# A change to a kernel

A Trainium2 kernel in raw Bass. Each change is traced through the code before it is run; then its result is given, and at the end why.

## The inputs

From the reference program:

~~~python
kernel_name = 'mk_cond_seq_d4_seqx_r4_2608f1'
~~~

The reference program's inputs, by name, type and shape:

~~~text
x: float32 [32, 64, 256]
cond_1024: float32 [32, 256]
mask_BxS_bf0: bool [32, 64]
L0_cond_w_adaln1: float32 [512, 256]
L0_cond_b_adaln1: float32 [512]
L0_cond_w_adaln2: float32 [512, 256]
L0_cond_b_adaln2: float32 [512]
L0_cond_wq: float32 [256, 256]
L0_cond_bq: float32 [256]
L0_cond_wk: float32 [256, 256]
L0_cond_bk: float32 [256]
L0_cond_wv: float32 [256, 256]
L0_cond_bv: float32 [256]
L0_cond_wo: float32 [256, 256]
L0_cond_bo: float32 [256]
L0_cond_w1: float32 [1024, 256]
L0_cond_b1: float32 [1024]
L0_cond_w2: float32 [256, 1024]
L0_cond_b2: float32 [256]
L1_cond_norm1_w: float32 [256]
L1_cond_norm1_b: float32 [256]
L1_cond_norm2_w: float32 [256]
L1_cond_norm2_b: float32 [256]
L1_cond_adaln1_W: float32 [256, 768]
L1_cond_adaln1_b: float32 [768]
L1_cond_adaln2_W: float32 [256, 768]
L1_cond_adaln2_b: float32 [768]
L1_cond_in_proj_W: float32 [256, 1024]
L1_cond_conv_w: float32 [512, 1, 4]
L1_cond_conv_b: float32 [512]
L1_cond_x_proj_W: float32 [512, 80]
L1_cond_dt_proj_W: float32 [16, 512]
L1_cond_dt_proj_b: float32 [512]
L1_cond_A_log: float32 [512, 32]
L1_cond_Dp: float32 [512]
L1_cond_out_proj_W: float32 [512, 256]
L1_cond_w1: float32 [256, 384]
L1_cond_w2: float32 [256, 384]
L1_cond_w3: float32 [384, 256]
L2_cond_Wqkv: float32 [256, 768]
L2_cond_Wproj: float32 [256, 256]
L2_cond_bproj: float32 [256]
L2_cond_W1: float32 [256, 1024]
L2_cond_b1: float32 [1024]
L2_cond_W2: float32 [1024, 256]
L2_cond_b2: float32 [256]
L2_cond_g1: float32 [256]
L2_cond_be1: float32 [256]
L2_cond_g2: float32 [256]
L2_cond_be2: float32 [256]
L2_cond_Wada: float32 [256, 1536]
L2_cond_bada: float32 [1536]
L3_cond_adaln_mamba_w: float32 [256, 768]
L3_cond_adaln_mamba_b: float32 [768]
L3_cond_adaln_mlp_w: float32 [256, 768]
L3_cond_adaln_mlp_b: float32 [768]
L3_cond_mlp_w1: float32 [256, 512]
L3_cond_mlp_w2: float32 [256, 512]
L3_cond_mlp_w3: float32 [512, 256]
L3_cond_fwd_in_w: float32 [256, 1024]
L3_cond_fwd_xproj_w: float32 [512, 640]
L3_cond_fwd_dt_bias: float32 [512]
L3_cond_fwd_A_log: float32 [512, 64]
L3_cond_fwd_D: float32 [512]
L3_cond_fwd_out_w: float32 [512, 256]
L3_cond_bwd_in_w: float32 [256, 1024]
L3_cond_bwd_xproj_w: float32 [512, 640]
L3_cond_bwd_dt_bias: float32 [512]
L3_cond_bwd_A_log: float32 [512, 64]
L3_cond_bwd_D: float32 [512]
L3_cond_bwd_out_w: float32 [512, 256]
~~~

## The kernel

This version passes the check below. Parts that the changes do not touch are left out, as marked.

~~~python
from contextlib import ExitStack
import numpy as np
import concourse.bass as bass
from concourse import mybir
P = 128
D = 256
KC = D // P
BATCH, SEQ = 32, 64
TOKENS = BATCH * SEQ
T = 512
NBLK = TOKENS // T
BB = T // SEQ
PAIRS = BB // 2
TT = T // P
HEADS, HD = 16, 16
HPC = P // HD
MLP = 1024
# ... lines 18 to 27 stand in the diff
EPS = 1e-5
VECTORS = [
    ("L0_cond_b_adaln1", 4), ("L0_cond_b_adaln2", 4), ("L0_cond_bq", 2), ("L0_cond_bk", 2),
# ... lines 31 to 45 left out
SITES = [
    dict(w="L0_cond_w_adaln1", at=0, b="L0_cond_b_adaln1", scale=0, shift=2, gate=None, norm=None, silu=False),
    dict(w="L0_cond_w_adaln2", at=0, b="L0_cond_b_adaln2", scale=0, shift=2, gate=None, norm=None, silu=False),
# ... lines 49 to 65 left out
MAMBA = {
# ... lines 67 to 108 left out
def mamba_steps(cfg):
    pe, act, dve = [], [], []
    for d in range(2):
# ... lines 112 to 123 left out
        pe += [f"dt{d}_{j}" for j in range(DC)] + [f"C{d}", f"B{d}", f"dtx{d}"]
        act += [f"soft{d}_0", f"soft{d}_1", f"B{d}", f"dtx{d}"]
        dve += [f"relu{d}_0", f"relu{d}_1", f"dtx{d}_0", f"relu{d}_2", f"relu{d}_3", f"C{d}", f"dtx{d}_1", f"dtxt{d}"]
        dve += [f"y{d}_{j}" for j in Y_ORDER]
# ... lines 128 to 139 left out
        pe += [f"gate{j}", f"up{j}"]
        act += [f"silu{j}"]
        dve += [f"glu{j}"]
# ... lines 143 to 153 stand in the diff
    ds = bass.ds
    ctx = ExitStack()
    with ctx:
# ... lines 157 to 168 left out
        IDENT = sb("ident", [P, P])
        MEAN = sb("mean_weights", [P, P])
        HMASK = sb("head_mask", [P, HPC])
        CAUSAL = sb("causal_add", [P, SEQ])
        KEYADD = sb("key_mask_add", [P, BATCH // 2, SEQ])
# ... lines 174 to 176 left out
        WA = sb("weights_a", [P, 6144])
        WC = sb("weights_c", [P, 15360])
        WORK = sb("work", [P, 21504])
        PS = ctx.enter_context(nc.psum_tensor("psum", [P, 8, T], f32))
        def region(base, at, *dims):
            n = int(np.prod(dims))
            v = base[:, at:at + n]
            if len(dims) == 1:
                return v
            names = "abcd"[:len(dims)]
            return v.rearrange(f"p ({' '.join(names)}) -> p {' '.join(names)}",
                               **{k: s for k, s in zip(names[1:], dims[1:])})
        H = H1 = sb("normed1", [P, KC, T])
        H2 = region(WORK, 0, KC, T)
        Q = region(WORK, 1024, KC, T)
        KF = region(WORK, 2048, KC, T)
        KBD = region(WORK, 3072, 2, KC, 2, HPC * SEQ)
        VBD = WORK[:, 7168:9216].rearrange("p (b h r d) -> p b h r d", b=BB, h=HEADS // 2, r=2)
        S = region(WORK, 14336, PAIRS, HEADS, SEQ)
        PT = region(WORK, 11264, 2, HEADS // 2, P)
        AO = region(WORK, 13312, KC, T)
        G = region(WORK, 14336, MLP // P, T)
        XC_A = region(WORK, 18432, KC, T)
        SQ_A = region(WORK, 19456, KC, T)
        RSTD_A = region(WORK, 20480, T)
        LN_A = (XC_A, SQ_A, RSTD_A)
        NEXT_A = (region(WORK, 3072, KC, T), region(WORK, 4096, KC, T), region(WORK, 5120, T))
        TMP_A = region(WORK, 20992, T)
        Z = region(WORK, 1024, DC, T)
# ... lines 206 to 228 stand in the diff
        sm = sb("row_sum", [P, PAIRS, HEADS])
        inverse = sb("row_inverse", [P, PAIRS, HEADS])
        WQKVO = region(WA, 0, KC, 4 * D)
        W1A, W2A = region(WA, 2048, KC, MLP), region(WA, 4096, MLP // P, D)
        W1 = dict(inp=region(WC, 0, KC, 2 * DI), rank=region(WC, 2048, DC, 16), B=region(WC, 2112, DC, 32),
                  C=region(WC, 2240, DC, 32),
                  dt=region(WC, 2624, 1, 512), out=region(WC, 3136, DC, D))
        WM1 = dict(w1=region(WC, 4160, KC, 384), w2=region(WC, 4928, KC, 384), w3=region(WC, 5696, 3, D))
        W3 = [dict(inp=region(WC, o, KC, 2 * DI), dt=region(WC, o + 2048, DC, DI), B=region(WC, o + 4096, DC, 64),
                   C=region(WC, o + 4352, DC, 64),
                   out=region(WC, o + 5120, DC, D)) for o in (0, 6144)]
        WM3 = dict(w1=region(WC, 12288, KC, 512), w2=region(WC, 13312, KC, 512), w3=region(WC, 14336, 4, D))
        ADA, at = {}, 0
        for s in SITES:
            if s["w"] not in ADA:
                n = a[s["w"]].shape[1]
                ADA[s["w"]] = region(WC, at, KC, n)
# ... lines 246 to 262 left out
            lists = attention_steps() if l in ATTN else mamba_steps(MAMBA[l])
            steps.append({e: Steps(sem(f"{e}_steps{l}"), n)
                          for e, n in zip(("pe", "act", "dve", "pool"), lists)})
# ... lines 266 to 281 stand in the diff
        @block.sync
        def _(sp):
            def load(dst, src, s):
                sp.dma_start(dst, src).then_inc(s, 16)
# ... lines 286 to 290 left out
            load(IDENT[:, :], a["ident"], dma_small)
            load(HMASK[:, :], a["head_mask"], dma_small)
            mask = a["mask"].rearrange("(p r) m -> r p m", r=2)
            for r in range(2):
                load(KEYU8[64 * r:64 * r + 64, :, :],
                     mask[r].unsqueeze(0).broadcast_to([64, BATCH // 2, SEQ]), dma_small)
# ... lines 297 to 305 left out
            sp.wait_ge(rank_zeroed, 1)
# ... lines 307 to 309 left out
            load(W1["B"], xp[:, :, 16:48], dma_w[1])
# ... lines 311 to 315 left out
            sp.wait_ge(steps[0]["dve"].semaphore, steps[0]["dve"].before(NBLK))
# ... lines 317 to 320 left out
            def spread_c(l, b, d):
                N, ss = MAMBA[l]["states"], scan_sems[l]
                r = b * 2 + d
                sp.wait_ge(steps[l]["dve"].semaphore, steps[l]["dve"].count(b, f"C{d}"))
                sp.dma_start(c_rows[d, 0:N, :], CROW[0:N, :]).then_inc(crow_out[l], 16)
# ... lines 326 to 332 stand in the diff
            with sp.Fori(0, NBLK) as b:
                for d in range(2):
                    spread_c(1, b, d)
            sp.wait_ge(steps[1]["dve"].semaphore, steps[1]["dve"].before(NBLK))
            for w, pre in zip(W3, ("fwd_", "bwd_")):
                xp = a[f"L3_cond_{pre}xproj_w"].rearrange(kp, p=P)
                load(w["inp"], a[f"L3_cond_{pre}in_w"].rearrange(kp, p=P), dma_w[3])
                load(w["dt"], xp[:, :, 0:DI], dma_w[3])
                load(w["B"], xp[:, :, DI:DI + 64], dma_w[3])
                load(w["C"], xp[:, :, DI + 64:DI + 128], dma_w[3])
# ... lines 343 to 345 left out
            with sp.Fori(0, NBLK) as b:
                for d in range(2):
                    spread_c(3, b, d)
                sp.wait_ge(steps[3]["dve"].semaphore, steps[3]["dve"].count(b, "end1"))
                sp.dma_start(out.rearrange(kp, p=P)[:, :, ds(b * T, T)], X[:, :, ds(b * T, T)]).then_inc(dma_out, 16)
            sp.wait_ge(dma_out, 16 * NBLK)
        NW = [6, 9, 4, 2 * 5 + 3]
        @block.tensor
        def _(pe):
            pe.wait_ge(dma_cond, 16 * 2)
            pe.wait_ge(cond_silu_ready, 1)
            for i, s in enumerate(SITES):
                pe.wait_ge(dma_ada[s["w"]], 16)
                for kind, first in enumerate((s["scale"], s["shift"], s["gate"])):
                    if first is None:
                        continue
                    for c in range(KC):
                        o = (kind * KC + c) * BATCH
                        for k in range(KC):
                            last = nc.tensor.matmul(
                                PS[:, i, o:o + BATCH], ADA[s["w"]][:, k, (first + c) * P:(first + c + 1) * P],
# ... lines 367 to 370 left out
            pe.wait_ge(dma_x, 16 * NBLK)
            for l in range(4):
                st = steps[l]
# ... lines 374 to 380 stand in the diff
                    pe.wait_ge(mods_ready, 1)
                else:
                    pe.wait_ge(steps[l - 1]["dve"].semaphore, steps[l - 1]["dve"].before(NBLK))
# ... lines 384 to 395 left out
                with pe.Fori(0, NBLK) as b:
                    def after(engine, name):
                        pe.wait_ge(st[engine].semaphore, st[engine].count(b, name))
                    pe.wait_ge(st["dve"].semaphore, st["dve"].previous(b, "next_h"))
                    def next_mean(bank):
                        nxt = ((b + 1) % NBLK) * T
                        average(bank, [X[:, k, ds(nxt, T)] for k in range(KC)], mine.sem("next_mean"))
                    def norms(bank, next_bank, ready):
                        after("act", "next_square")
                        average(next_bank + 1, [NEXT[1][:, k, :] for k in range(KC)], mine.sem("next_var"))
                        average(bank, [X[:, k, ds(b * T, T)] for k in range(KC)], mine.sem("ln2_mean"),
# ... lines 407 to 502 left out
                    cfg, ss = MAMBA[l], scan_sems[l]
                    N = cfg["states"]
# ... lines 505 to 511 left out
                    for d in range(2):
# ... lines 513 to 539 left out
                        linear(f"C{d}", PS[0:N, 1, :], [w["C"][:, k, :] for k in range(DC)], xs, DC)
                        for t in range(TT):
                            for k in range(DC):
                                last = nc.tensor.matmul(PS[:, 0, t * N:(t + 1) * N],
                                                        XS[:, k, t * P:(t + 1) * P], w["B"][:, k, :],
                                                        start=(k == 0), stop=(k == DC - 1))
                        last.then_inc(mine.sem(f"B{d}"), 1)
                        after("act", f"B{d}")
                        after("dve", f"C{d}")
                        for j in range(DC):
                            if j % 2 == 0:
                                after("dve", f"dtx{d}_{j // 2}")
                            for t in range(TT):
                                last = nc.tensor.transpose(PS[:, t, j * P:(j + 1) * P],
# ... lines 554 to 602 stand in the diff
                        elif not cfg["conv"]:
                            project_in(1, range(DC))
                        if d == 1 or not cfg["conv"]:
                            last = [None] * KC
                            for k in Y_ORDER:
                                after("dve", f"y{d}_{k}")
                                for c in range(KC):
                                    last[c] = nc.tensor.matmul(PS[:, 2 + 2 * d + c, :], w["out"][:, k, c * P:(c + 1) * P],
                                                               HB[:, k, :], start=(k == Y_ORDER[0]),
                                                               stop=(k == Y_ORDER[-1]))
# ... lines 613 to 629 left out
        def _(act):
# ... lines 631 to 643 left out
            for l in range(4):
                st = steps[l]
                mine = st["act"]
# ... lines 647 to 653 stand in the diff
                def rsqrt(bank, rstd, done):
                    f(rstd, PS[:, bank, :], ACT.Ln, bias=EPSC[:, 0:1])
                    act.drain()
                    f(rstd, rstd, ACT.Exp, scale=-0.5).then_inc(done, 1)
# ... lines 658 to 666 left out
                with act.Fori(0, NBLK) as b:
                    def after(engine, name):
                        act.wait_ge(st[engine].semaphore, st[engine].count(b, name))
# ... lines 670 to 679 left out
                    if l in ATTN:
# ... lines 681 to 699 left out
                        for p in range(PAIRS):
# ... lines 701 to 705 left out
                            f(PT[:, p % 2, :, :], PS[:, 4:6, :].rearrange("p a (h n) -> p (a h) n", n=P),
                              ACT.Copy).then_inc(mine.sem(f"pt{p}"), 1)
# ... lines 708 to 719 left out
                    cfg, ss = MAMBA[l], scan_sems[l]
                    N = cfg["states"]
                    for d in range(2):
# ... lines 723 to 726 left out
                        if d == 0 or not cfg["conv"]:
                            if d == 1:
                                after("dve", f"y0_{Y_ORDER[-1]}")
                            for j in range(2 * DC):
# ... lines 731 to 733 left out
                                elif cfg["conv"]:
                                    f(XPRE[:, j, :], PS[:, 4 + j, :], ACT.Copy).then_inc(mine.sem(f"in{d}_{j}"), 1)
                                else:
                                    f(XS[:, j, :], PS[:, 4 + j, :], ACT.Silu).then_inc(mine.sem(f"in{d}_{j}"), 1)
                        if cfg["conv"]:
# ... lines 739 to 745 left out
                            f(DTR[0:16, :], PS[0:16, 3, :], ACT.Copy).then_inc(mine.sem(f"rank{d}"), 1)
                        tables(EXP_LN)
                        for h in range(2):
# ... lines 749 to 752 left out
                            act.drain()
                            f(SOFT[:, two, :], SOFT[:, two, :], ACT.Exp, scale=-1.0)
                            act.drain()
                            f(SOFT[:, two, :], SOFT[:, two, :], ACT.Ln,
                              bias=ONEC[:, 0:1]).then_inc(mine.sem(f"soft{d}_{h}"), 1)
                        after("pe", f"B{d}")
                        f(BT[:, :, 0:N], PS[:, 0, 0:TT * N].rearrange("p (t n) -> p t n", t=TT),
                          ACT.Copy).then_inc(mine.sem(f"B{d}"), 1)
                        runc = (b * 2 + d) * (N * DC) + CREDIT
                        lo = 1 - d
                        def decay_of(n, j):
                            act.wait_ge(ss["state_ready"], runc + n * DC + (j + 1 - DC))
                            seqs = DA[:, j, :].rearrange("p (b s) -> p b s", s=SEQ)
# ... lines 766 to 798 stand in the diff
                        after("pe", f"gate{j}")
                        f(SG[:, j, :], PS[:, 2 * j, :], ACT.Silu).then_inc(mine.sem(f"silu{j}"), 1)
        @block.vector
        def _(dve):
# ... lines 803 to 807 left out
            for i, s in enumerate(SITES):
                dve.wait_ge(mods_psum, i + 1)
                for kind, first in ((SHIFT, s["shift"]), (GATE, s["gate"]), (SCALE, s["scale"])):
                    if first is None:
                        continue
                    c = VCOL[s["b"]] + first
                    v.tensor_tensor(MOD[:, i, kind, :, :],
                                    PS[:, i, kind * KC * BATCH:(kind + 1) * KC * BATCH].rearrange(
                                        "p (c n) -> p c n", c=KC),
                                    VEC[:, c:c + KC].unsqueeze(2).broadcast_to([P, KC, BATCH]), ALU.add)
                dve.drain()
                v.tensor_scalar(MOD[:, i, SCALE, :, :], MOD[:, i, SCALE, :, :], 1.0, None, ALU.add)
                dve.drain()
                if s["norm"]:
                    wcol, bcol = (VEC[:, VCOL[n]:VCOL[n] + KC].unsqueeze(2).broadcast_to([P, KC, BATCH])
                                  for n in s["norm"])
                    product = TMP_A[:, 0:KC * BATCH].rearrange("p (c n) -> p c n", c=KC)
                    v.tensor_tensor(product, MOD[:, i, SCALE, :, :], bcol, ALU.mult)
                    dve.drain()
                    v.tensor_tensor(MOD[:, i, SHIFT, :, :], MOD[:, i, SHIFT, :, :], product, ALU.add)
                    v.tensor_tensor(MOD[:, i, SCALE, :, :], MOD[:, i, SCALE, :, :], wcol, ALU.mult)
                    dve.drain()
            dve.wait_ge(dma_small, 16 * NSMALL)
            v.tensor_scalar(KEYADD[:, :, :], KEYU8[:, :, :], -3e38, 10.0, ALU.mult, ALU.mult).then_inc(const_ready, 1)
            dve.wait_ge(decay_exp, 1)
            v.tensor_scalar(A1[:, :, :], A1[:, :, :], -1.0, None, ALU.mult)
            v.tensor_scalar(A3[:, :, :, :], A3[:, :, :, :], -1.0, None, ALU.mult)
            v.tensor_copy(ZERO[:, :], ZERO[:, :]).then_inc(mods_ready, 1)
            for l in range(4):
# ... lines 837 to 844 stand in the diff
                    return ap.rearrange("p (b s) -> p b s", s=SEQ)
                def modulation(site, kind, c, b):
                    return MOD[:, site, kind, c, ds(b * BB, BB)].unsqueeze(2).broadcast_to([P, BB, SEQ])
                def centre(bank, xc, b, done):
                    for c in range(KC):
                        last = v.tensor_tensor(xc[:, c, :], X[:, c, ds(b * T, T)], PS[:, bank, :], ALU.subtract)
# ... lines 851 to 855 left out
                def scale_norm(site, xc, h, b):
                    for c in range(KC):
                        v.tensor_tensor(seqs(h[:, c, :]), seqs(xc[:, c, :]), modulation(site, SCALE, c, b), ALU.mult)
                def modulate(site, rstd, h, b, done):
                    for c in range(KC):
                        v.tensor_tensor(h[:, c, :], h[:, c, :], rstd, ALU.mult)
                    dve.drain()
                    for c in range(KC):
                        last = v.tensor_tensor(seqs(h[:, c, :]), seqs(h[:, c, :]), modulation(site, SHIFT, c, b),
                                               ALU.add)
# ... lines 866 to 870 left out
                dve.drain()
                dve.wait_ge(ld["pe"].semaphore, ld["pe"].lead("lead_mean"))
                centre(0, LN[0], 0, at_end(ld["dve"], "lead_centred"))
                dve.drain()
                scale_norm(2 * l, LN[0], H1, 0)
                dve.drain()
                dve.wait_ge(ld["act"].semaphore, ld["act"].lead("lead_rstd"))
                modulate(2 * l, LN[2], H1, 0, at_end(ld["dve"], "lead_h"))
                dve.drain()
                dve.sem_inc(mine.semaphore, BASE)
                with dve.Fori(0, NBLK) as b:
                    def after(engine, name):
                        dve.wait_ge(st[engine].semaphore, st[engine].count(b, name))
# ... lines 884 to 888 left out
                    def next_centre(bank):
                        after("pe", "next_mean")
                        centre(bank, NEXT[0], nxt, at_end(mine, "next_centred"))
                        dve.drain()
                        scale_norm(2 * l, NEXT[0], H1, nxt)
                    def norms(bank):
                        after("pe", "ln2_mean")
                        centre(bank, LN[0], b, lambda c: mine.sem(f"ln2_centred{c}"))
                        dve.drain()
# ... lines 898 to 902 left out
                    def residual(name, c, bank, bias, site, tmp):
                        if site is None:
                            v.scalar_tensor_tensor(out=xblk(c), in0=PS[:, bank, :], scalar=bias, in1=xblk(c),
                                                   op0=ALU.add, op1=ALU.add).then_inc(mine.sem(name), 1)
# ... lines 907 to 909 left out
                        dve.drain()
                        v.tensor_tensor(xblk(c), xblk(c), tmp, ALU.add).then_inc(mine.sem(name), 1)
                        dve.drain()
                    if l in ATTN:
                        cfg = ATTN[l]
                        site = lambda i: 2 * l + i if cfg["gated"] else None
                        def sub(p):
                            after("pe", f"score{p}")
                            add = KEYADD[:, ds(b * PAIRS + p, 1), :] if l == 0 else CAUSAL[:, :].unsqueeze(1)
# ... lines 919 to 923 left out
                            dve.drain()
                            v.reduce_max(mx[:, :], s, AX.X)
                            dve.drain()
                            v.tensor_tensor(s, s, mx[:, :].unsqueeze(2).broadcast_to([P, HEADS, SEQ]),
                                            ALU.subtract).then_inc(mine.sem(f"sub{p}"), 1)
                        def normalise(p):
# ... lines 930 to 932 left out
                            dve.drain()
                            v.reciprocal(inverse[:, p, :], sm[:, p, :]).then_inc(mine.sem(f"inverse{p}"), 1)
                        dve.drain()
# ... lines 936 to 948 left out
                        dve.drain()
                        continue
                    cfg, ss = MAMBA[l], scan_sems[l]
                    N = cfg["states"]
                    for d in range(2):
# ... lines 954 to 956 left out
                        if cfg["conv"] and d == 0:
                            for tap in range(3, -1, -1):
                                shift = 3 - tap
                                for j in range(DC):
# ... lines 961 to 967 left out
                                    last = v.scalar_tensor_tensor(
                                        out=dst[:, :, shift:SEQ], in0=src[:, :, 0:SEQ - shift], scalar=wt,
                                        in1=dst[:, :, shift:SEQ], op0=ALU.mult, op1=ALU.add)
                                    if shift == 3:
                                        last.then_inc(mine.sem(f"conv{d}_{j}"), 1)
                                if shift < 3:
                                    dve.drain()
                        for h in range(2):
                            two = slice(2 * h, 2 * h + 2)
                            for j in (2 * h, 2 * h + 1):
                                after("pe", f"dt{d}_{j}")
                                v.tensor_scalar(DT[:, j, :], PS[:, 4 + j, :], vec(dt_bias, j), 0.0,
                                                ALU.add, ALU.max).then_inc(mine.sem(f"relu{d}_{j}"), 1)
                            dve.drain()
                            if h == 1:
                                after("pe", f"C{d}")
                                v.tensor_copy(CROW[0:N, :], PS[0:N, 1, :]).then_inc(mine.sem(f"C{d}"), 1)
                            after("act", f"soft{d}_{h}")
                            v.tensor_tensor(DT[:, two, :], DT[:, two, :], SOFT[:, two, :], ALU.add)
                            dve.drain()
                            v.tensor_tensor(HB[:, two, :], DT[:, two, :], XS[:, two, :],
                                            ALU.mult).then_inc(mine.sem(f"dtx{d}_{h}"), 1)
# ... lines 990 to 1060 stand in the diff
                                last.then_inc(mine.sem(f"y{d}_{j}"), 1)
                        dve.drain()
                        if l == 1 and d == 0:
                            continue
                        if l == 1:
                            for j in range(DC):
                                v.tensor_tensor(HB[:, j, :], HB[:, j, :], YS[:, j, :], ALU.add)
                            dve.drain()
                        for j in Y_ORDER:
                            v.tensor_tensor(HB[:, j, :], HB[:, j, :], Z[:, j, :],
                                            ALU.mult).then_inc(mine.sem(f"y{d}_{j}"), 1)
# ... lines 1072 to 1077 left out
                    for j in range(cfg["hidden"]):
                        after("pe", f"up{j}")
                        after("act", f"silu{j}")
                        v.tensor_tensor(GLU[:, j, :], SG[:, j, :], PS[:, 2 * j + 1, :],
                                        ALU.mult).then_inc(mine.sem(f"glu{j}"), 1)
# ... lines 1083 to 1085 left out
                    dve.drain()
        @block.gpsimd
        def _(pool):
            g = nc.gpsimd
            g.memset(CAUSAL[:, :], 0.0)
            pool.drain()
# ... lines 1092 to 1094 left out
            pool.drain()
            g.memset(VBD, 0.0).then_inc(vbd_zeroed, 1)
            pool.sem_inc(const_ready, 1)
# ... lines 1098 to 1100 left out
            pool.drain()
            pool.sem_inc(rank_zeroed, 1)
            for l in range(4):
                st = steps[l]
                mine = st["pool"]
                pool.sem_inc(mine.semaphore, BASE)
# ... lines 1107 to 1109 left out
                if l in MAMBA:
                    pool.sem_inc(scan_sems[l]["prod_ready"], CREDIT)
                with pool.Fori(0, NBLK) as b:
                    if l in ATTN:
# ... lines 1114 to 1126 left out
                        for p in range(PAIRS):
                            pool.wait_ge(st["dve"].semaphore, st["dve"].count(b, f"inverse{p}"))
                            g.tensor_tensor(S[:, p, :, :], S[:, p, :, :],
                                            inverse[:, p, :].unsqueeze(2).broadcast_to([P, HEADS, SEQ]),
                                            ALU.mult).then_inc(mine.sem(f"norm{p}"), 1)
                        continue
                    cfg, ss = MAMBA[l], scan_sems[l]
                    N = cfg["states"]
                    if cfg["conv"]:
                        for j in range(DC):
# ... lines 1137 to 1141 left out
                            def by_sequence(ap, first, count):
                                return ap.rearrange("p (b s) -> p b s", s=SEQ)[:, :, first:first + count]
                            g.tensor_tensor(by_sequence(total, 0, SEQ), by_sequence(XPRE[:, j, :], 0, SEQ),
                                            weight(3, SEQ), ALU.mult)
                            for shift in (1, 2, 3):
                                count = SEQ - shift
                                g.tensor_tensor(by_sequence(part, 0, count),
                                                by_sequence(XPRE[:, j, :], shift, count),
                                                weight(3 - shift, count), ALU.mult)
                                pool.drain()
                                into = total
                                if shift == 3:
                                    pool.wait_ge(st["dve"].semaphore, st["dve"].count(b, f"conv0_{j}"))
                                    into = XPRE[:, j, :]
                                last = g.tensor_tensor(by_sequence(into, 0, count), by_sequence(total, 0, count),
                                                       by_sequence(part, 0, count), ALU.add)
                                if shift < 3:
                                    pool.drain()
                            last = g.tensor_copy(by_sequence(XPRE[:, j, :], SEQ - 3, 3),
                                                 by_sequence(total, SEQ - 3, 3))
                            last.then_inc(mine.sem(f"conv1_{j}"), 1)
                            pool.drain()
# ... lines 1164 to 1192 stand in the diff
          "L1_cond_A_log", "L1_cond_out_proj_W", "L1_cond_w1", "L1_cond_w2", "L1_cond_w3", "L2_cond_Wqkv",
          "L2_cond_Wproj", "L2_cond_W1", "L2_cond_W2", "L2_cond_Wada", "L3_cond_adaln_mamba_w",
          "L3_cond_adaln_mlp_w", "L3_cond_mlp_w1", "L3_cond_mlp_w2", "L3_cond_mlp_w3", "L3_cond_fwd_in_w",
# ... lines 1196 to 1222 left out
~~~

## The check

Each version is built for the chip and then run in the instruction-level simulator with its race detector on. The run must end, and the outputs must be finite and agree with the reference within bounds. A version can fail by a data race, a semaphore race, a deadlock, NaN or inf, wrong values, a read of memory that it has not written, or a refusal by the build. The simulator fills memory that was never written with NaN and refuses most reads of bytes that still belong to an earlier tile. The race detector takes semaphore waits and drains, with what follows from them, as order. Queue order serves between TensorE's matmuls and transposes, except in the row-tile case below; on another engine it does not order a compute instruction's write after an earlier compute instruction's read, whatever the distance. It also counts as data races, when nothing orders them, two engines on one PSUM bank and 32-partition quadrant, reads included; two matmuls from different row tiles of one tiling mode into one bank and quadrant; and two Pool instructions in which different Q7 cores both read or both write the same 16 partitions, the cores being counted from each operand's start partition. A wait on an engine's compute instruction covers its earlier compute instructions. Most reads of SBUF or PSUM bytes last written under another tensor's name are refused, padding included.

## Change 1, to the kernel above

~~~diff
--- before.py
+++ after.py
@@ -18,10 +18,7 @@
 DI = 512
 DC = DI // P
 UN = 4
-PAIRED = 2
-SINGLE = DC - PAIRED
-VECTOR_PRODUCTS = 1
-Y_ORDER = [*range(PAIRED, DC), *range(PAIRED)]
+Y_ORDER = [*range(DC)]
 ACT_TILES = 3
 BASE = 12
 CREDIT = 16
@@ -143,11 +140,6 @@
     pe += ["down0", "down1"]
     dve += ["end0", "end1"]
     return pe, act, dve, [f"conv1_{j}" for j in range(DC)] if cfg["conv"] else []
-def products(states, run, group, k, j):
-    per_pair = 2 * DC - VECTOR_PRODUCTS
-    assert k % 2 == 0 or j < 0 or j >= VECTOR_PRODUCTS
-    return ((run * (states // 2) + group * (UN // 2)) * per_pair
-            + (k // 2 * per_pair + (k % 2) * (DC - VECTOR_PRODUCTS) + (j + 1) + CREDIT))
 def build(nc, a, out, c_rows):
     f32, u8 = mybir.dt.float32, mybir.dt.uint8
     ALU, ACT, AX = mybir.AluOpType, mybir.ActivationFunctionType, mybir.AxisListType
@@ -206,23 +198,24 @@
         XS = region(WORK, 3072, DC, T)
         DT = region(WORK, 5120, DC, T)
         DTXT = region(WORK, 7168, TT, DI)
-        UT = region(WORK, 9216, 2, TT, DI)
+        DIAG = region(WORK, 9216, 2, TT, P)
         DA = region(WORK, 13312, DC, T)
         HB = region(WORK, 15360, DC, T)
         PR = region(WORK, 17408, DC, T)
+        HSTATE = (HB, region(WORK, 10240, DC, T))
         BT = region(WORK, 19456, TT, 64)
         CROW = WORK[0:64, 19712:20224]
-        CB = {1: region(WC, 11264 + PAIRED * T, 2, 2, T), 3: region(WA, PAIRED * T, 2, 2, T)}
+        CB = {1: region(WC, 11264 + DC * T, 2, 2, T), 3: region(WA, DC * T, 2, 2, T)}
         XC_M, SQ_M = region(WORK, 9216, KC, T), region(WORK, 10240, KC, T)
         RSTD_M, TMP_M = region(WORK, 11264, T), region(WORK, 11776, T)
         LN_M = (XC_M, SQ_M, RSTD_M)
         NEXT_M = (region(WORK, 7168, KC, T), region(WORK, 8192, KC, T), region(WORK, 12288, T))
-        PR2 = {1: region(WC, 11264, PAIRED, T), 3: region(WA, 0, PAIRED, T)}
+        PRODUCT = {1: (PR, region(WC, 11264, DC, T)), 3: (PR, region(WA, 0, DC, T))}
         SOFT = PR
         SG = region(WORK, 13312, 4, T)
         GLU = region(WORK, 15360, 4, T)
         XPRE = region(WC, 6656, DC, T)
-        CONV = region(WC, 11264 + (PAIRED + 4) * T, 2, T)
+        CONV = region(WORK, 12288, 2, T)
         YS = region(WC, 8704, DC, T)
         DTR = region(WC, 10752, T)
         mx = sb("row_max", [P, HEADS])
@@ -266,16 +259,12 @@
         crow_out = {l: sem(f"crow_out{l}") for l in MAMBA}
         c_loaded = {l: [sem(f"c_loaded{l}_slot{s}") for s in range(2)] for l in MAMBA}
         scan_sems = {l: {n: sem(f"{n}{l}") for n in (
-            "scaled_act",
-            "scaled_dve",
+            "diag_ready",
             "input_ready",
             "decay_ready",
             "state_ready",
             "prod_ready",
-            "prod_vector",
             "sum_done",
-            "pair_added",
-            "pair_summed",
         )} for l in MAMBA}
         NSMALL = 7
         block = ctx.enter_context(nc.Block())
@@ -326,7 +315,7 @@
                 with sp.Fori(0, N // UN) as i:
                     sp.wait_ge(crow_out[l], r * 16 + 16)
                     for s in range(2):
-                        sp.wait_ge(ss["pair_summed"], (r * (N // 2) + i * (UN // 2) + s - 1) * PAIRED + CREDIT)
+                        sp.wait_ge(ss["prod_ready"], r * N + i * UN + 2 * s - 2 + CREDIT)
                         sp.dma_start(CB[l][:, s, :, :],
                                      c_rows[d, ds(i * UN + 2 * s, 2), :].unsqueeze(0).broadcast_to([P, 2, T])
                                      ).then_inc(c_loaded[l][s], 16)
@@ -374,7 +363,7 @@
                 mine = st["pe"]
                 pe.sem_inc(mine.semaphore, BASE)
                 if l in MAMBA:
-                    for n in ("input_ready", "sum_done", "pair_summed"):
+                    for n in ("input_ready", "sum_done"):
                         pe.sem_inc(scan_sems[l][n], CREDIT)
                 pe.wait_ge(dma_w[l], 16 * NW[l])
                 if l == 0:
@@ -554,49 +543,42 @@
                                                            HB[:, j, t * P:(t + 1) * P], IDENT[:, :])
                         last.then_inc(mine.sem(f"dtx{d}"), 1)
                         runc = (b * 2 + d) * (N * DC) + CREDIT
-                        run_act = (b * 2 + d) * (N * ACT_TILES) + CREDIT
-                        run_dve = (b * 2 + d) * (N * (TT - ACT_TILES)) + CREDIT
-                        run_pair = (b * 2 + d) * (N // 2 * PAIRED) + CREDIT
-                        def transpose_input(n, j, parity):
+                        run = (b * 2 + d) * N + CREDIT
+                        def scan_input(n, j, parity):
                             if j == 0:
-                                pe.wait_ge(ss["scaled_act"], run_act + (n + 1) * ACT_TILES)
-                                pe.wait_ge(ss["scaled_dve"], run_dve + (n + 1) * (TT - ACT_TILES))
+                                pe.wait_ge(ss["diag_ready"], run + n + 1)
                             pe.wait_ge(ss["state_ready"], runc + n * DC + (j + 1 - DC))
                             for t in range(TT):
-                                last = nc.tensor.transpose(PS[:, 4 + j, t * P:(t + 1) * P],
-                                                           UT[:, parity, t, j * P:(j + 1) * P], IDENT[:, :])
+                                last = nc.tensor.matmul(PS[:, 4 + j, t * P:(t + 1) * P],
+                                                        DTXT[:, t, j * P:(j + 1) * P], DIAG[:, parity, t, :],
+                                                        start=True, stop=True)
                             last.then_inc(ss["input_ready"], 1)
-                        def add_up(i, k, j, first, final):
-                            pe.wait_ge(ss["prod_ready"], products(N, b * 2 + d, i, k, j))
-                            nc.tensor.matmul(PS[:, j, :], IDENT[:, :], PR[:, j, :], start=first,
-                                             stop=final).then_inc(ss["sum_done"], 1)
-                        def add_up_pair(pair, j, first, final):
-                            pe.wait_ge(ss["pair_added"], run_pair + pair * PAIRED + (j + 1))
-                            nc.tensor.matmul(PS[:, j, :], IDENT[:, :], PR2[l][:, j, :], start=first,
-                                             stop=final).then_inc(ss["pair_summed"], 1)
-                        for j in range(DC):
-                            transpose_input(0, j, 0)
+                        def add_up(n, j, parity, first, final):
+                            if j == 0:
+                                pe.wait_ge(ss["prod_ready"], run + n + 1)
+                            last = nc.tensor.matmul(PS[:, j, :], IDENT[:, :], PRODUCT[l][parity][:, j, :],
+                                                    start=first, stop=final)
+                            if j == DC - 1:
+                                last.then_inc(ss["sum_done"], 1)
                         after("act", f"dtx{d}")
                         after("dve", f"dtxt{d}")
+                        for j in range(DC):
+                            scan_input(0, j, 0)
                         def states(i, first, final):
                             for k in range(UN):
                                 n = i * UN + k
-                                more = not (final and k == UN - 1)
                                 for j in range(DC):
-                                    if more:
-                                        transpose_input(n + 1, j, (k + 1) % 2)
-                                    if j == PAIRED - 1 and k % 2 == 0 and not (first and k == 0):
-                                        for c in range(PAIRED):
-                                            add_up_pair(i * (UN // 2) + (k // 2 - 1), c, first and k == 2, False)
-                                    if j >= PAIRED:
-                                        add_up(i, k, j, first and k == 0, not more)
-                            if final:
-                                for c in range(PAIRED):
-                                    add_up_pair(N // 2 - 1, c, False, True)
+                                    if not (first and k < 2):
+                                        add_up(n - 2, j, k % 2, first and k == 2, False)
+                                    if not (final and k == UN - 1):
+                                        scan_input(n + 1, j, (k + 1) % 2)
                         states(0, True, False)
                         with pe.Fori(1, N // UN - 1) as i:
                             states(i, False, False)
                         states(N // UN - 1, False, True)
+                        for n in (N - 2, N - 1):
+                            for j in range(DC):
+                                add_up(n, j, n % 2, False, n == N - 1)
                         pe.wait_ge(ss["state_ready"], runc + N * DC)
                         if d == 1:
                             next_mean(6)
@@ -647,7 +629,7 @@
                 act.sem_inc(mine.semaphore, BASE)
                 if l in MAMBA:
                     ss = scan_sems[l]
-                    for n in ("scaled_act", "decay_ready"):
+                    for n in ("diag_ready", "decay_ready"):
                         act.sem_inc(ss[n], CREDIT)
                 def square(xc, sq, done):
                     f(sq, xc, ACT.Square).then_inc(done, 1)
@@ -766,33 +748,35 @@
                             dts = DT[:, j, :].rearrange("p (b s) -> p b s", s=SEQ)
                             f(seqs[:, :, lo:lo + SEQ - 1], dts[:, :, lo:lo + SEQ - 1], ACT.Exp,
                               scale=decay[:, j, ds(n, 1)]).then_inc(ss["decay_ready"], 1)
-                        def scale_input(n, parity, t):
-                            act.wait_ge(ss["input_ready"], runc + n * DC - DC)
-                            f(UT[:, parity, t, :], DTXT[:, t, :], ACT.Copy,
-                              scale=BT[:, t, ds(n, 1)]).then_inc(ss["scaled_act"], 1)
+                        def diagonal(n, parity, t):
+                            if t == 0:
+                                act.wait_ge(ss["input_ready"], runc + n * DC - DC)
+                            last = f(DIAG[:, parity, t, :], IDENT[:, :], ACT.Copy, scale=BT[:, t, ds(n, 1)])
+                            if t == TT - 1:
+                                last.then_inc(ss["diag_ready"], 1)
                         for j in range(DC):
                             after("dve", f"dtx{d}_{j // 2}")
                             decay_of(0, j)
+                        act.drain()
+                        for t in range(TT):
+                            diagonal(0, 0, t)
                         after("pe", f"dtx{d}")
-                        for t in range(ACT_TILES):
-                            f(UT[:, 0, t, :], PS[:, t, :], ACT.Copy,
-                              scale=BT[:, t, 0:1]).then_inc(ss["scaled_act"], 1)
                         for t in range(ACT_TILES):
                             last = f(DTXT[:, t, :], PS[:, t, :], ACT.Copy)
                         last.then_inc(mine.sem(f"dtx{d}"), 1)
-                        act.drain()
-                        def decays(i, first, final):
+                        for t in range(TT):
+                            diagonal(1, 1, t)
+                        def decays(i, final):
                             for k in range(UN):
                                 n = i * UN + k
                                 for j in range(DC):
-                                    if not (first and k == 0):
-                                        decay_of(n, j)
-                                    if j < ACT_TILES and not (final and k == UN - 1):
-                                        scale_input(n + 1, (k + 1) % 2, j)
-                        decays(0, True, False)
-                        with act.Fori(1, N // UN - 1) as i:
-                            decays(i, False, False)
-                        decays(N // UN - 1, False, True)
+                                    if not (final and k == UN - 1):
+                                        decay_of(n + 1, j)
+                                    if not (final and k >= UN - 2):
+                                        diagonal(n + 2, k % 2, j)
+                        with act.Fori(0, N // UN - 1) as i:
+                            decays(i, False)
+                        decays(N // UN - 1, True)
                     norms(0, 6)
                     tables(SILU)
                     for j in range(cfg["hidden"]):
@@ -837,8 +821,7 @@
                 st = steps[l]
                 mine = st["dve"]
                 if l in MAMBA:
-                    for n in ("scaled_dve", "state_ready", "prod_vector", "pair_added"):
-                        dve.sem_inc(scan_sems[l][n], CREDIT)
+                    dve.sem_inc(scan_sems[l]["state_ready"], CREDIT)
                 if l == 0:
                     dve.wait_ge(dma_x, 16 * NBLK)
                 def seqs(ap):
@@ -990,71 +973,30 @@
                         first = 0 if d == 0 else SEQ - 1
                         v.memset(DA.rearrange("p j (b s) -> p (j b) s", s=SEQ)[:, :, first:first + 1], 0.0)
                         dve.drain()
-                        after("act", f"B{d}")
                         after("pe", f"dtx{d}")
-                        for t in range(ACT_TILES, TT):
-                            v.tensor_scalar(UT[:, 0, t, :], PS[:, t, :], BT[:, t, 0:1], None,
-                                            ALU.mult).then_inc(ss["scaled_dve"], 1)
                         for t in range(ACT_TILES, TT):
                             last = v.tensor_copy(DTXT[:, t, :], PS[:, t, :])
                         last.then_inc(mine.sem(f"dtxt{d}"), 1)
                         dve.drain()
                         runc = (b * 2 + d) * (N * DC) + CREDIT
-                        run_vector = (b * 2 + d) * (N // 2 * VECTOR_PRODUCTS) + CREDIT
-                        def scale_input(n, parity):
-                            dve.wait_ge(ss["input_ready"], runc + n * DC - DC)
-                            for t in range(ACT_TILES, TT):
-                                v.tensor_scalar(UT[:, parity, t, :], DTXT[:, t, :], BT[:, t, ds(n, 1)], None,
-                                                ALU.mult).then_inc(ss["scaled_dve"], 1)
-                        def states(i, final):
+                        run = (b * 2 + d) * N + CREDIT
+                        with dve.Fori(0, N // UN) as i:
                             for k in range(UN):
                                 n = i * UN + k
+                                state = HSTATE[k % 2]
                                 for j in range(DC):
                                     dve.wait_ge(ss["input_ready"], runc + n * DC + (j + 1))
                                     dve.wait_ge(ss["decay_ready"], runc + n * DC + (j + 1))
-                                    if k % 2 or j >= VECTOR_PRODUCTS:
-                                        dve.wait_ge(ss["prod_ready"], products(N, b * 2 + d, i, k - 1, j))
-                                    else:
-                                        dve.wait_ge(ss["prod_vector"], run_vector
-                                                    + (i * (UN // 2) + k // 2) * VECTOR_PRODUCTS
-                                                    + (j + 1 - VECTOR_PRODUCTS))
+                                    if j == 0:
+                                        dve.wait_ge(ss["prod_ready"], run + n - 1)
                                     step = slice(None, None, -1) if d else slice(None)
-                                    v.tensor_tensor_scan(HB[:, j, step], DA[:, j, step], PS[:, 4 + j, step],
+                                    v.tensor_tensor_scan(state[:, j, step], DA[:, j, step], PS[:, 4 + j, step],
                                                          0.0, ALU.mult, ALU.add).then_inc(ss["state_ready"], 1)
-                                    if j == 0 and not (final and k == UN - 1):
-                                        scale_input(n + 1, (k + 1) % 2)
-                                    if k % 2 and j == max(VECTOR_PRODUCTS, 1):
-                                        for c in range(VECTOR_PRODUCTS):
-                                            multiply_odd(i, k, c)
-                                    if k % 2 and 0 <= j - (DC - PAIRED) < PAIRED:
-                                        add_pair(i, k, j - (DC - PAIRED))
-                        def multiply_odd(i, k, j):
-                            dve.wait_ge(ss["state_ready"], runc + (i * UN + k) * DC + (j + 1))
-                            dve.wait_ge(c_loaded[l][k // 2], (b * 2 + d) * (N // UN * 16) + i * 16 + 16)
-                            dve.wait_ge(ss["pair_summed"], (b * 2 + d) * (N // 2 * PAIRED)
-                                        + (i * (UN // 2) + k // 2) * PAIRED + (CREDIT + j + 1 - PAIRED))
-                            v.tensor_tensor(PR2[l][:, j, :], HB[:, j, :], CB[l][:, k // 2, 1, :],
-                                            ALU.mult).then_inc(ss["prod_vector"], 1)
-                        def add_pair(i, k, j):
-                            q = k
-                            if j < VECTOR_PRODUCTS:
-                                q = k - 1
-                                dve.wait_ge(ss["prod_vector"], run_vector
-                                            + (i * (UN // 2) + k // 2) * VECTOR_PRODUCTS + (j + 1))
-                            dve.wait_ge(ss["prod_ready"], products(N, b * 2 + d, i, q, j))
-                            v.tensor_tensor(PR2[l][:, j, :], PR2[l][:, j, :], PR[:, j, :],
-                                            ALU.add).then_inc(ss["pair_added"], 1)
-                        with dve.Fori(0, N // UN - 1) as i:
-                            states(i, False)
-                        states(N // UN - 1, True)
                         into = YS if l == 1 and d == 0 else HB
                         dve.drain()
                         for j in Y_ORDER:
-                            if j == PAIRED:
-                                dve.wait_ge(ss["sum_done"], (b * 2 + d) * (N * SINGLE) + (CREDIT + N * SINGLE))
-                            elif j == 0:
-                                dve.wait_ge(ss["pair_summed"],
-                                            (b * 2 + d) * (N // 2 * PAIRED) + (CREDIT + N // 2 * PAIRED))
+                            if j == Y_ORDER[0]:
+                                dve.wait_ge(ss["sum_done"], run + N)
                             last = v.scalar_tensor_tensor(out=into[:, j, :], in0=XS[:, j, :], scalar=vec(skip, j),
                                                           in1=PS[:, j, :], op0=ALU.mult, op1=ALU.add)
                             if l == 1 and d == 0:
@@ -1164,29 +1106,17 @@
                     for d in range(2):
                         run_c = (b * 2 + d) * (N // UN * 16) + 16
                         runc = (b * 2 + d) * (N * DC) + CREDIT
-                        run_single = (b * 2 + d) * (N * SINGLE) + CREDIT
-                        run_pair = (b * 2 + d) * (N // 2 * PAIRED) + CREDIT
+                        run = (b * 2 + d) * N + CREDIT
                         with pool.Fori(0, N // UN) as i:
                             for k in range(UN):
                                 n = i * UN + k
                                 if k % 2 == 0:
                                     pool.wait_ge(c_loaded[l][k // 2], run_c + i * 16)
-                                for j in range(DC):
-                                    pool.wait_ge(ss["state_ready"], runc + n * DC + (j + 1))
-                                    if k % 2 and j < VECTOR_PRODUCTS:
-                                        continue
-                                    into = PR[:, j, :]
-                                    if j >= PAIRED:
-                                        pool.wait_ge(ss["sum_done"], run_single + n * SINGLE + (j + 1 - DC))
-                                    elif k % 2 == 0:
-                                        pool.wait_ge(ss["pair_added"],
-                                                     run_pair + (i * (UN // 2) + k // 2) * PAIRED + (j + 1 - PAIRED))
-                                    else:
-                                        pool.wait_ge(ss["pair_summed"],
-                                                     run_pair + (i * (UN // 2) + k // 2) * PAIRED + (j + 1 - PAIRED))
-                                        into = PR2[l][:, j, :]
-                                    g.tensor_tensor(into, HB[:, j, :], CB[l][:, k // 2, k % 2, :],
-                                                    ALU.mult).then_inc(ss["prod_ready"], 1)
+                                pool.wait_ge(ss["sum_done"], run + n - 1)
+                                pool.wait_ge(ss["state_ready"], runc + n * DC + DC)
+                                g.tensor_tensor(PRODUCT[l][k % 2], HSTATE[k % 2],
+                                                CB[l][:, k // 2, k % 2, :].unsqueeze(1).broadcast_to([P, DC, T]),
+                                                ALU.mult).then_inc(ss["prod_ready"], 1)
 _TRANSPOSED = ("L0_cond_w_adaln1", "L0_cond_w_adaln2", "L0_cond_wq", "L0_cond_wk", "L0_cond_wv",
                "L0_cond_wo", "L0_cond_w1", "L0_cond_w2")
 _PLAIN = ("L1_cond_adaln1_W", "L1_cond_adaln2_W", "L1_cond_in_proj_W", "L1_cond_x_proj_W", "L1_cond_dt_proj_W",
~~~

### Trace

1. Hunks in order.
   - Constants: `PAIRED`, `SINGLE`, `VECTOR_PRODUCTS` go and `Y_ORDER` becomes 0,1,2,3.
   - `products` is removed.
   - Regions: `UT` is replaced by `DIAG` at 9216. `HSTATE` is added (HB plus WORK 10240). `CB` shifts, `PRODUCT` replaces `PR2`, and `CONV` moves to WORK 12288.
   - Semaphores: `diag_ready` is new, and five are gone.
   - SP: the C-row load waits on `prod_ready`.
   - PE: matmuls by `DIAG` go into banks 4-7, and sums go into banks 0-3 two states late.
   - ACT: builds diagonals. DVE: only scans. Pool: one product per state.

2. Space. In WORK, DTXT is 7168-9216, DIAG is 2·4·128=1024 so 9216-10240, HSTATE[1] is 10240-12288, CONV is 12288-13312 and DA starts at 13312. Then come HB 15360, PR 17408-19456 and BT 19456-19712. In WC, PRODUCT[1][1] is 11264-13312 and CB[1] is 13312-15360, exactly the end. DTR ends at 11264. In WA, PRODUCT is 0-2048 and CB is 2048-4096 of 6144. The scan buffers are disjoint.

3. Arithmetic. `matmul(PS[.., t*P..], DTXT[:, t, j*P..], DIAG[:, parity, t, :])` gives lhsT.T @ rhs, so out[c, tok] = DTXT[tok, c]·B[tok]. That equals the old transpose of the scaled input. Each 128-column slice has its own start. The Trainium skill's PSUM page says first_mm clears bits over the bank but not data, and no slice accumulates further. The values stand.

4. DIAG supply. Is `IDENT` loaded before ACT reads it? It is loaded on `dma_small`. DVE waits `16 * NSMALL` and then raises `mods_ready`, PE waits for that, and ACT waits for PE `B{d}`. BT is written by ACT and `act.drain()` precedes `diagonal(0, 0, t)`. Both reads are ordered.

5. DIAG reuse. `diagonal(n)` waits `input_ready >= runc + n*DC - DC`. For n=2 that is runc+4, so input 0 is done and parity 0 is free. For n=0 it is runc-4, so the previous run's N-2 is done. For n=1 it is runc, so N-1 is done. The first layer run needs 12 against a credit of 16. The trips run: 0 and 1 up front, loop n+2, and the last group only k<2, giving N diagonals in all. PE waits `run + n + 1`. The counts match.

6. BT rewrite for the next run is an ACT write after ACT reads. PE's last scan input waited for the last diagonal, PE's `B{d}` comes later, and ACT waits for it. The chain through PE supplies the order that ACT's queue would not.

7. Decays. 0 is up front. Then n+1 goes through the loop, and the last group skips k=3, so N·DC increments. `decay_of(n+1,j)` waits for runc+(n+1)·4+j+1-4, which is scan (n,j). DA is free.

8. DTXT. ACT writes tiles 0-2 and DVE writes tile 3. PE waits `after("act", dtx)` and `after("dve", dtxt)` before `scan_input(0...)`. Overwriting it in the next run follows PE's `dtx`, issued after all scan matmuls. Those same waits cover the reads of dt banks 4-7 and of transposes in banks 0-3 before PE rewrites them. DVE's removed `after("act", B)` guarded BT reads, which no longer exist.

9. States. DVE scan n at j=0 waits `prod_ready >= run + n - 1`, which is products through n-2, the last readers of HSTATE[k%2]. For n=0 it is run-1: the previous run's N-2 read HB. For n=1 it is run: N-1 read HSTATE[1]. The write after write passes through the same product. HB also holds dt·x, read by PE transposes, and `after("pe", dtx)` precedes the scans. No gap appears.

10. Products. Pool waits `sum_done >= run + n - 1`, so sums through n-2 are done and the buffer is free. It waits `state_ready >= runc + n*DC + DC`, so all four tiles are done. SOFT shares PR, but DVE's soft add precedes its scans, and the next SOFT write follows PE `dt`. The operands are [P,4,512] in SBUF with a broadcast, legal for Pool.

11. Sums on PE: iteration n adds n-2 from k=2 of the first group, with start there. The tail adds N-2 and N-1, and stop is on N-1. `sum_done` rises N times per run. It sits on j=3 only; PE matmuls complete in order, so DVE's `run + N` covers banks 0-3.

12. C rows. Slot s for group i replaces rows 4i+2s-4 and 4i+2s-3. The threshold 4i+2s-2 plus credit means products through 4i+2s-3. For i=0, s=0 it is the previous run's N-3. It is exact, and Pool's wait on `c_loaded` keeps one load in flight per slot semaphore.

13. Deadlock? Scan n needs input n, decay n and product n-2. PE issues input n in iteration n-1, after sum n-3. Product n-2 needs sum n-4. ACT's diagonal n+2 needs input n, and diagonal n+1 came an iteration earlier. Each of these edges points to an earlier state or to an earlier step of the same state, so there is no cycle.

14. `Y_ORDER`. Layer 3, d=0 puts its out-projection in banks 2 and 3. Could PE write them after y0_0 while DVE still reads bank 3? The `scalar_tensor_tensor` pass raises y only for l=1, d=0. Elsewhere `dve.drain()` precedes the multiply by Z that raises y, so all bank reads are finished. In layer 1 the out-projection runs only for d=1, in banks 4 and 5.

15. CONV at 12288 overlaps `NEXT_M`'s rstd (12288-12800) and attention's PT. PE's block start waits for the previous `next_h`. ACT fills XPRE after the PE projections, and Pool convolves after that. The exact waits in lines 1137-1141 and those of d=1 on `conv1` are left out. The next rstd comes only after run d=1 in printed order. Old UT reached 13312, which explains why CONV lived elsewhere; UT is gone.

16. The norm buffers: XC_M over DIAG, and SQ_M, RSTD_M and TMP_M over HSTATE[1]. DVE centres after `sum_done >= run+N`, hence after all DIAG matmuls and all Pool reads. ACT squares follow DVE. At the next block the residual's temporary is closed by `dve.drain()`.

17. No fault was found. The riskiest new access is the relocated CONV against the next-block rstd, closed by `pe.wait_ge(... previous(b, "next_h"))` as far as the printed lines show. The next riskiest is HSTATE reuse, closed by `run + n - 1`. The forecast is a pass.

Verdict before the run: it passes the check (chance of passing: 88 in 100).

### Result

The version passed the check. It also gave the right result on a Trainium2 chip.

## Why change 1 passed

A near version failed with a data race:

~~~text
RaceCondition: Single-core race (core 0)
READ(work) without proper synchronization with prior op WRITE(work) which is Activation instruction #187, but this READ is only synchronized with Activation instructions through #185.
Prior Instruction I-4027 : ACT Activation wait:S[pe_steps1]>=R[Activation_tmp_4024] out=[dt.float32@work_set+19456:[[21504, 128], [64, 4], [1, 32]]] in=[dt.float32@psum_set:[[4096, 128], [1, 128]], 0, 1, 0] func=ActivationFunctionType.Copy  update:S[act_steps1]++1
[cut]
~~~

From that version to this one:

~~~diff
--- before.py
+++ after.py
@@ -755,9 +755,10 @@
                             if t == TT - 1:
                                 last.then_inc(ss["diag_ready"], 1)
-                        for t in range(TT):
-                            diagonal(0, 0, t)
                         for j in range(DC):
                             after("dve", f"dtx{d}_{j // 2}")
                             decay_of(0, j)
+                        act.drain()
+                        for t in range(TT):
+                            diagonal(0, 0, t)
                         after("pe", f"dtx{d}")
                         for t in range(ACT_TILES):
~~~

The easiest place to break is ACT reading `BT` shortly after ACT wrote it. The copy ending in `mine.sem(f"B{d}")` writes `BT`, and `diagonal(0, 0, t)` takes `BT[:, t, ds(n, 1)]` as its `scale`.

In the original kernel the first such ACT read came after `after("pe", f"dtx{d}")`. PE raises that only after its own `after("act", f"B{d}")`, so the write was complete. The change issues the first diagonals before that wait. The wait in `diagonal` is on `input_ready`, which for n = 0 concerns an earlier run, and `decay_of` waits on DVE work that does not depend on this `BT` write. Only the `act.drain()` before the loop orders the read.

The near version had the diagonals first and no drain. Its message names Activation instruction #187, a Copy to `work_set+19456` with shape `[64, 4], [1, 32]`: `BT` in layer 1. The reader was synchronized only through #185. The message does not name the reader; it is likely the first `diagonal(0, 0, t)`.

The deciding rule is the check's: waits and drains order accesses, but ACT queue order does not make a write complete. The Trainium skill's VectorE page reports a related stale ScalarE `scale` operand measured on trn2. The near version on a chip is not run.

The trace in hindsight. The forecast was right. Step 4 decided it: it names ACT as the writer of `BT` and `act.drain()` as the line before the first diagonals, which is the line the near version lacked. Step 17 ranks the moved `CONV` and the `HSTATE` reuse above it, so the access that failed in the near version was closed but not named as the riskiest.

Recounted: `DIAG` is 1024 columns ending at 10240, `CB[1]` ends at 15360, and the C-row threshold covers products through 4i+2s-3.

Step 15 rested on left-out lines for the `conv1` waits. The pass shows that the checker found no race on `CONV` there, without showing which line orders it.

To carry over. When a change moves an ACT read of a `scale` operand ahead of a cross-engine wait, check whether that wait was what proved the earlier ACT write complete, and look for a drain or semaphore wait between the write and the moved read.
